# A change to a kernel

A Trainium2 kernel in raw Bass. Each change is traced through the code before it is run; then its result is given, and at the end why.

## The inputs

The reference program's inputs, by name, type and shape:

~~~text
x: float32 [8, 64, 256]
ctx_1024: float32 [8, 1601, 256]
L0_xattn_ln_gamma: float32 [256]
L0_xattn_ln_beta: float32 [256]
L0_xattn_w_q: float32 [256, 1024]
L0_xattn_w_kv: float32 [256, 2048]
L0_xattn_w_out: float32 [1024, 256]
L0_xattn_b_out: float32 [256]
L0_xattn_gate: float32 [1]
L0_attn_Wq: float32 [256, 512]
L0_attn_Wk: float32 [256, 512]
L0_attn_Wv: float32 [256, 512]
L0_attn_Wo: float32 [512, 256]
L0_attn_bo: float32 [256]
L0_ffn_W_router: float32 [256, 8]
L0_ffn_b_router: float32 [8]
L0_ffn_W1: float32 [8, 256, 1024]
L0_ffn_b1: float32 [8, 1024]
L0_ffn_W2: float32 [8, 1024, 256]
L0_ffn_b2: float32 [8, 256]
~~~

## The kernel

This version passes the check below. Parts that the changes do not touch are left out, as marked.

~~~python
from contextlib import ExitStack
import concourse.bass as bass
from concourse import mybir
F32 = mybir.dt.float32
F32R = mybir.dt.float32r
U32 = mybir.dt.uint32
I32 = mybir.dt.int32
ALU = mybir.AluOpType
ACT = mybir.ActivationFunctionType
AX = mybir.AxisListType
P = 128
B, Q, D = 8, 64, 256
S = 1601
H, DH = 16, 64
TOK = B * Q
MT = TOK // P
DT = D // P
TPB = H * Q // P
GT = 4
# ... lines 20 to 33 left out
LH, LD = 8, 64
HID = LH * LD
HP = HID // P
NE, FF = 8, 1024
FT = FF // P
EPS = 1e-5
TK = 2 * P
NOV = 3
NZ = NE - 1 + NOV
NU = NZ + 1
ROWS = NE * TOK
# ... lines 45 to 56 stand in the diff
    g, j = k // SJ, k % SJ
    jobs = []
    if 2 * SJ <= k + UNIT_LEAD < 2 * SJ * B:
        jobs.append(("ctx", k + UNIT_LEAD))
    if j in (1, 4, 7, 10) and GPB <= g + 1 < NG:
        jobs.append(("qk", g + 1, j // 3))
# ... lines 63 to 77 left out
def build(nc, x, ctx_n, ctx_t, gamma, beta, w_q, w_kt, w_v, w_out, b_out, gate, Wq, Wk, Wv, Wo, bo,
          W_router, b_router, W1, b1, W2, b2, out):
    with ExitStack() as es:
        def sb(name, shape, dt=F32):
            return es.enter_context(nc.sbuf_tensor(name, shape, dt))
        def sem(name):
            return es.enter_context(nc.semaphore(name))
# ... lines 85 to 88 left out
        x_sb = sb("x_sb", [P, MT, D])
        ident = sb("ident", [P, P])
# ... lines 91 to 104 left out
        h_hi = sb("h_hi", [P, FT, TOK], F32R)
# ... lines 106 to 111 left out
        h_lo = sb("h_lo", [P, FT, TOK], F32R)
# ... lines 113 to 116 left out
        b1_sb = sb("b1_sb", [P, NE, FT])
        b2_sb = sb("b2_sb", [NE, D])
        eidx = sb("eidx", [P, NE])
# ... lines 120 to 122 left out
        logit = sb("logit", [P, MT, NE])
# ... lines 124 to 131 left out
        gw = sb("gw", [P, MT, NE])
        gwT = sb("gwT", [NE, TOK])
        score_scope = ExitStack()
        def ssb(name, shape):
            return score_scope.enter_context(nc.sbuf_tensor(name, shape, F32R))
# ... lines 137 to 142 left out
        def csb(name, shape):
            return chain_scope.enter_context(nc.sbuf_tensor(name, shape, F32))
# ... lines 145 to 154 left out
        all_ones = csb("all_ones", [P, P])
# ... lines 156 to 159 left out
        def zsb(name, shape, dt=F32):
            return sparse_scope.enter_context(nc.sbuf_tensor(name, shape, dt))
# ... lines 162 to 164 left out
        y_hi = zsb("y_hi", [P, 2, D], F32R)
        y_lo = zsb("y_lo", [P, 2, D], F32R)
        y_w2 = zsb("y_w2", [P, 2, D], F32R)
        place = zsb("place", [P, 2, TOK], F32R)
        at_row = zsb("at_row", [P, MT, P])
        at_col = zsb("at_col", [P, MT])
        rows_col = zsb("rows_col", [P, 2])
# ... lines 172 to 176 left out
        lnT_hi = sb("lnT_hi", [P, DT, TOK], F32R)
        with nc.sbuf_tensor("cmax", [P, 2, GW], F32) as cmax:
            pass
        lnT_lo = sb("lnT_lo", [P, DT, TOK], F32R)
# ... lines 181 to 187 left out
        def lsb(name, shape, dt=F32):
            return loop_scope.enter_context(nc.sbuf_tensor(name, shape, dt))
        cn = lsb("cn", [P, SJ, CNW], F32R)
        pro_scope = ExitStack()
        def psb(name, shape, dt=F32):
            return pro_scope.enter_context(nc.sbuf_tensor(name, shape, dt))
# ... lines 194 to 210 left out
        def tsb(name, shape, dt=F32):
            return tail.enter_context(nc.sbuf_tensor(name, shape, dt))
        w1_hi = tsb("w1_hi", [P, 2, DT, FF], F32R)
        w1_lo = tsb("w1_lo", [P, 2, DT, FF], F32R)
        w2_sp = tsb("w2_sp", [P, 2, FT, 2 * D], F32R)
# ... lines 216 to 219 left out
        cnt = tsb("cnt", [P, MT, NE])
        pos = tsb("pos", [P, MT, NE])
        both = tsb("both", [P, MT, 2, NE])
# ... lines 223 to 228 left out
        overe = tsb("overe", [P, NE])
# ... lines 230 to 235 left out
        sps = es.enter_context(nc.psum_tensor("sps", [P, 2, 512], F32))
        scp = es.enter_context(nc.psum_tensor("scp", [P, GT, 512], F32))
        wps = es.enter_context(nc.psum_tensor("wps", [P, 2, 512], F32))
        trp = [sps[:, 0, :], sps[:, 1, :]]
        up, wp = wps[:, 0, :], wps[:, 1, :]
# ... lines 241 to 291 left out
        chain_dve = [sem(f"chain_dve{m}") for m in range(MT)]
        chain_pool = [sem(f"chain_pool{m}") for m in range(MT)]
        eidx_ok = sem("eidx_ok")
        gates_pe = sem("gates_pe")
        gwT_ok = sem("gwT_ok")
        b2_added = sem("b2_added")
# ... lines 298 to 300 left out
        w_ready = sem("w_ready")
        h_ok = sem("h_ok")
        hf_ok = sem("hf_ok")
        hh_ok = sem("hh_ok")
        hl_ok = sem("hl_ok")
        y_ok = sem("y_ok")
        y_stage = sem("y_stage")
        yc_ok = sem("yc_ok")
# ... lines 309 to 313 left out
        route = sem("route")
        scattered = sem("scattered")
        over_ok = sem("over_ok")
# ... lines 317 to 322 left out
        yb_ok = sem("yb_ok")
# ... lines 324 to 330 left out
        y_hi_ok = sem("y_hi_ok")
        y_lo_ok = sem("y_lo_ok")
# ... lines 333 to 340 left out
        def wait(eng, s, v):
            if not fixed(v):
                eng.wait_ge(s, v)
# ... lines 344 to 351 left out
        def w_quarter(s, part):
            if part < DT:
                return w1_raw[:, s, part, :], w1_hi[:, s, part, :], w1_lo[:, s, part, :]
            fs = slice((part - DT) * FT // 2, (part - DT + 1) * FT // 2)
            return w2_raw[:, s, fs, :], w2_sp[:, s, fs, 0:D], w2_sp[:, s, fs, D:2 * D]
        xT_hi = lnT_hi[:].rearrange("p t (r q) -> p r t q", r=2)
        xT_lo = lnT_lo[:].rearrange("p t (r q) -> p r t q", r=2)
        def unit_done(w):
            return 16 if w == 0 else 16 + FT * w
        def low_count(w):
            return 4 * (w + 1)
        def b1_unit(w, f):
# ... lines 364 to 387 stand in the diff
                slot = job[1] % 2
                cols = slice(job[2] * P, (job[2] + 1) * P)
                return raw[:, r, :, :], qk_hi[:, slot, :, cols], qk_lo[:, slot, :, cols]
            j = job[1] % SJ
            w = P if j < SJ - 1 else SL
            if job[1] // SJ % 2 == 0:
                cols = slice(P * j, P * j + w)
                return raw[:, r, :, 0:w], ct_hi[:, :, cols], ct_lo[:, :, cols]
            return (raw[0:w, r, :, :].rearrange("p t f -> p (t f)"), cn[0:w, j, 0:D], cn[0:w, j, D + 2:CNW])
        def may_split(eng, job, i):
            r = JOB_NO[shift(job, 1 if not isinstance(i, int) else i)] % RR
            eng.wait_ge(raw_in[r], linear(i, lambda q: (JOB_NO[shift(job, q)] // RR + 1) * 16))
            if job[0] == "qk":
                wait(eng, scores_ok, linear(i, lambda q: (shift(job, q)[1] - 1) * SJ))
            elif job[1] // SJ % 2 == 0:
                wait(eng, scores_ok, linear(i, lambda q: shift(job, q)[1] - SJ + 1))
            else:
                wait(eng, pv_ok, linear(i, lambda q: shift(job, q)[1] - 2 * SJ + 1))
        block = es.enter_context(nc.Block())
        @block.sync
        def _(sp):
            for m in range(MT):
                sp.dma_start(x_sb[:, m, :], x[P * m:P * (m + 1), :]).then_inc(x_in, 16)
# ... lines 411 to 414 left out
            def load_ctx_t(count, r, b, j):
                wait(sp, split_ok, count)
                w = P if j < SJ - 1 else SL
                src = ctx_t[b, :, P * j:P * j + w].rearrange("(t p) s -> p t s", p=P)
                sp.dma_start(raw[:, r, :, 0:w], src).then_inc(raw_in[r], 16)
            ctx_rows = ctx_n.rearrange("b s d -> (b s) d")
            def load_ctx(count, r, b, j):
                wait(sp, split_ok, count)
                w = P if j < SJ - 1 else SL
                sp.dma_start(raw[0:w, r, :, :].rearrange("p t f -> p (t f)"),
                             ctx_rows[bass.ds(b * S + P * j, w), :]).then_inc(raw_in[r], 16)
            def load_qk(count, r, n):
                wait(sp, split_ok, count)
# ... lines 428 to 450 left out
            def load_weights():
# ... lines 452 to 459 left out
                sp.dma_start(b1_sb[:], b1).then_inc(tw_in, 16)
                sp.dma_start(b2_sb[:], b2).then_inc(tw_in, 16)
# ... lines 462 to 528 left out
            for m in range(MT):
                sp.wait_ge(placed_ok, m + 1)
                sp.dma_start(out[P * m:P * (m + 1), :], x_sb[:, m, :]).then_inc(stored, 16)
            sp.wait_ge(stored, 16 * MT)
        @block.gpsimd
        def _(pool):
# ... lines 535 to 545 left out
            for j in range(SJ):
                last = pool.memset(cn[:, j, D:D + 2].bitcast(F32), 1.0)
            last.then_inc(ones_ok, 1)
            pool.iota(eidx[:], pattern=[[1, NE]], base=0, channel_multiplier=0,
                      allow_small_or_imprecise_dtypes=True).then_inc(eidx_ok, 1)
            def split(src, hi, lo, hi_count, done):
# ... lines 552 to 554 left out
                pool.tensor_tensor(hi, src, z.broadcast_to(tuple(src.shape)), ALU.add).then_inc(split_hi, 1)
                pool.wait_ge(split_hi, hi_count + 1)
                pool.tensor_tensor(lo, src, hi.bitcast(F32), ALU.subtract).then_inc(done, 1)
# ... lines 558 to 571 left out
            def chain_rstd(m, which):
                pool.wait_ge(chain_dve[m], DVE_NO[("eps1", "eps2")[which - 1]])
                pool.tensor_tensor(rstd[:, m:m + 1], mv[:, m, 1:2], mhalf[:], ALU.pow).then_inc(chain_pool[m], 1)
            def low_weights(w, part):
                raw_w, hi, lo = w_quarter(w % 2, part)
                pool.wait_ge(whi_ok, w * 4 + part + 1)
                if w >= 2:
                    pool.tensor_tensor(lo, raw_w, hi.bitcast(F32), ALU.subtract).then_inc(w_ready, 1)
                    return
                for c in range(FF // D):
                    cs = (slice(None), slice(c * D, (c + 1) * D)) if part < DT else (slice(None), c)
                    ins = pool.tensor_tensor(lo[cs], raw_w[cs], hi[cs].bitcast(F32), ALU.subtract)
                ins.then_inc(w_ready, 1)
            def scatter(m):
                if m == 0:
                    pool.wait_ge(zeroed, 16 * 2 * ZROWS)
                pool.wait_ge(route, ROUTE_NO["slot_b" if m == MT - 1 else "slot_a"])
                pool.wait_ge(chain_dve[m], DVE_NO["ln2"])
                for j in range(2):
                    pool.indirect_dma_start(
                        xg_dram, bass.IndirectOffsetOnAxis(slot_i[:, m, j:j + 1], 0),
                        xln[:, m, :], None).then_inc(scattered, 16)
            def gather(m):
                for j in range(2):
                    pool.indirect_dma_start(
                        ytok[:, m, j, :], None, yg_dram,
                        bass.IndirectOffsetOnAxis(slot_i[:, m, j:j + 1], 0)).then_inc(gathered[m], 16)
            pool.wait_ge(scores_ok, NSLOT)
            link(pool.memset(all_ones[:], 1.0))
            pool.affine_select(out=before_it[:], in_=all_ones[:], compare_op=ALU.is_gt, fill=0.0, base=0,
                               pattern=[[1, P]], channel_multiplier=-1).then_inc(mats_ok, 1)
            for m, which in ((0, 1), (1, 1), (0, 2), (2, 1), (1, 2), (3, 1), (2, 2)):
                chain_rstd(m, which)
            pool.wait_ge(mbc_ok, NG)
            pool.iota(trio[:], pattern=[[1, NE], [-1, NE]], base=1, channel_multiplier=0,
# ... lines 607 to 619 stand in the diff
                    low_weights(w, part)
                if w == 2:
                    pool.iota(rows_col[:], pattern=[[P, 2]], base=0, channel_multiplier=1,
                              allow_small_or_imprecise_dtypes=True).then_inc(rows_ok, 1)
            for i in range(2):
                pool.wait_ge(yg_out[i], 16 * ((NZ - i) // 2))
# ... lines 626 to 628 left out
        def _(act):
            act.wait_ge(var_ok, 1)
            act.activation(sd[:], mv[:, :, 1], ACT.Sqrt).then_inc(sd_ok, 1)
            def q_high(t):
                act.wait_ge(pro_q, t + 1)
                act.activation(qT_hi[:, t, :], q_bank(t), ACT.Copy, scale=float(DH) ** -0.5).then_inc(pro_qh, 1)
# ... lines 635 to 663 left out
            def exps(i, u):
# ... lines 665 to 669 left out
                wait(act, pv_ok, linear(i, lambda q: q * PASS + u - PR + 1))
                act.activation(pt_hi[0:rows(j), r, :], p, ACT.Copy).then_inc(hi_ok, 1)
            def take_ut(i, u):
                for x in range(2):
                    act.wait_ge(ut_ok, linear(i, lambda q: (q * (PASS // SJ) + u // SJ - 2) * 2 + x + 1))
                    if x == 0:
                        wait(act, wv_ok, linear(i, lambda q: q * (PASS // SJ) + u // SJ - 2))
# ... lines 677 to 699 left out
            def chain(m, o):
                r, bank = m % 2, chain_bank(m)
                def after_pe(name):
                    act.wait_ge(chain_pe[m], PE_NO[name])
                def after_dve(name):
                    act.wait_ge(chain_dve[m], DVE_NO[name])
# ... lines 706 to 712 left out
                elif o == 5:
# ... lines 714 to 716 left out
                    act.activation(v_sb[:, r, :], bank, ACT.Copy).then_inc(chain_act[m], 1)
                elif o == 6:
                    after_pe("KT")
                    act.activation(kn[:, r, :], bank, ACT.Copy).then_inc(chain_act[m], 1)
# ... lines 721 to 728 left out
                elif o == 13:
                    after_pe("T2")
                    ps = bank[:, 0:D].rearrange("p (t q) -> p t q", q=P)
                    if m == 0:
                        act.wait_ge(split_ok, len(JOBS))
                    act.activation(lnT_hi[:, :, m * P:(m + 1) * P], ps, ACT.Copy).then_inc(chain_act[m], 1)
                    act.activation(lnT[:, r, :, :], ps, ACT.Copy).then_inc(chain_act[m], 1)
                elif o == 15:
                    after_dve("diff")
                    act.activation(texp[:, m:m + 1], tdiff[:, m:m + 1], ACT.Exp).then_inc(chain_act[m], 1)
            def high_weights(w, part):
                s = w % 2
                raw_w, hi, _ = w_quarter(s, part)
                act.wait_ge(w1_in[s] if part < DT else w2_in[s], 16 * (w // 2 + 1))
# ... lines 743 to 752 stand in the diff
                for m in chains_in(k, 1):
                    chain(m, k - CHAIN_AT[m])
                if k < DRAIN:
                    slot(0, k, k)
                for m in chains_in(k, 0):
                    chain(m, k - CHAIN_AT[m])
                if k - W_HI_AT in range(4):
# ... lines 760 to 781 stand in the diff
                if z >= 2:
                    act.wait_ge(yg_out[z % 2], 16 * (z // 2))
                b0 = 2 * (z % 2)
                act.activation(ybuf[:, z % 2, :, :], scp[:, b0:b0 + 2, 0:D], ACT.Copy).then_inc(ya_ok, 1)
            def relu_z(z, f):
                p = z + 2
                act.wait_ge(h_ok, p * FT + (f + 1))
                act.activation(hbank(f)[:, 0:TK], hbank(f)[:, 0:TK], ACT.Relu,
                               bias=b1_unit(z + 1, f)).then_inc(hf_ok, 1)
            take_xt(0)
            for z in range(NZ):
# ... lines 793 to 801 left out
            b0 = 2 * ((NZ - 1) % 2)
            for a in range(2):
                act.wait_ge(y_ok, unit_done(NZ - 1) + (a + 1) * FT // 2)
                act.activation(y_hi[:, a, :], scp[:, b0 + a, 0:D], ACT.Copy).then_inc(y_hi_ok, 1)
            for a in range(2):
                act.wait_ge(y_lo_ok, a + 1)
                act.activation(y_w2[:, a, :], scp[:, b0 + a, D:2 * D], ACT.Copy).then_inc(y_w2_ok, 1)
        @block.vector
        def _(dve):
# ... lines 811 to 817 left out
            for m in range(MT):
                dve.wait_ge(dve_step, collected[m])
                last = step(dve.bn_aggr(mv[:, m, :], stats[:, m, :]))
            dve.wait_ge(dve_step, last)
            dve.tensor_scalar(mv[:, :, 1], mv[:, :, 1], 1.0 + EPS, EPS + EPS * EPS, ALU.mult, ALU.add).then_inc(var_ok, 1)
            dve.wait_ge(sd_ok, 1)
            dve.wait_ge(dve_step, step(dve.reciprocal(rstd[:], sd[:])))
            for m in range(MT):
                dve.tensor_scalar(xn[:, m, :], x_sb[:, m, :], mv[:, m, 0:1], rstd[:, m:m + 1],
                                  ALU.subtract, ALU.mult).then_inc(xn_ok, 1)
            dve.wait_ge(small_in, 32)
            for dt in range(DT):
                dve.wait_ge(pro_tr, dt + 1)
                dve.tensor_scalar(xnT[:, dt, :], trp[dt], gamma_c[:, dt:dt + 1], beta_c[:, dt:dt + 1],
                                  ALU.mult, ALU.add).then_inc(pro_trc, 1)
            def q_low(t):
                dve.wait_ge(pro_qh, t + 1)
                dve.scalar_tensor_tensor(out=qT_lo[:, t, :], in0=q_bank(t), scalar=float(DH) ** -0.5,
                                         in1=qT_hi[:, t, :].bitcast(F32), op0=ALU.mult,
                                         op1=ALU.subtract).then_inc(pro_ql, 1)
            def take_qk(t):
                if t >= STAGED:
                    dve.wait_ge(qk_out[t % STAGED], 16 * (t // STAGED))
                for dt in range(DT):
                    dve.wait_ge(pro_k, DT * t + dt + 1)
                    dve.tensor_copy(stage[t % STAGED][:, :, dt * P + Q:(dt + 1) * P],
                                    scp[:, 2 * dt + 1, :].rearrange("p (b q) -> p b q", q=Q)).then_inc(pro_kc_dve, 1)
            def first_low(t):
                dve.wait_ge(first_hi, t + 1)
                dve.tensor_tensor(first_qk(qk_lo, t), first_stage(t), first_qk(qk_hi, t).bitcast(F32),
                                  ALU.subtract).then_inc(first_lo, 1)
            for t in range(GT):
# ... lines 850 to 852 left out
                dve.tensor_tensor(wkt_lo[:, ts_, :], wkt_sb[:, ts_, :], wkt_hi[:, ts_, :].bitcast(F32),
                                  ALU.subtract).then_inc(wkt_lo_ok, 1)
# ... lines 855 to 867 left out
            def running_max(i, u):
                j, par = u % SJ, u // SJ % 2
                dve.wait_ge(out_ok, linear(i, lambda q: q * PASS + u + 1))
                src = sps[0:rows(j), u % 2, :]
# ... lines 872 to 928 left out
            def chain(m, o):
                r, bank = m % 2, chain_bank(m)
# ... lines 931 to 1019 left out
                elif o == 15:
                    after_act("exp_diff")
                    done(dve.tensor_scalar(tsum[:, m:m + 1], texp[:, m:m + 1], 1.0, None, ALU.add))
# ... lines 1023 to 1025 left out
                    done(dve.tensor_tensor(tw[:, m, 1:2], tw[:, m, 0:1], texp[:, m:m + 1], ALU.mult))
                    after("w1")
                    done(dve.tensor_scalar(gw[:, m, :], eidx[:], topf[:, m, 0:1], tw[:, m, 0:1],
                                           ALU.is_equal, ALU.mult))
                    done(dve.tensor_scalar(sel[:, m, :], eidx[:], topf[:, m, 1:2], tw[:, m, 1:2],
                                           ALU.is_equal, ALU.mult))
                    after("sel")
                    done(dve.tensor_tensor(gw[:, m, :], gw[:, m, :], sel[:, m, :], ALU.add))
                    done(dve.scalar_tensor_tensor(out=tw2[:, m, :], in0=topf[:, m, :], scalar=0.0, in1=tw[:, m, :],
# ... lines 1035 to 1060 stand in the diff
                if k < DRAIN:
                    slot(0, k, k)
                for m in chains_in(k, 0):
                    chain(m, k - CHAIN_AT[m])
            def routes(m0, m1, x):
# ... lines 1066 to 1072 stand in the diff
                after("pos")
                dve.tensor_tensor(both[:, m0:m1, :, :], onehot[:, m0:m1, :, :],
                                  pos[:, m0:m1, :].unsqueeze(2).broadcast_to((P, n, 2, NE)), ALU.mult).then_inc(route, 1)
                after("both")
                dve.tensor_reduce(slotf[:, m0:m1, :], both[:, m0:m1, :, :], AX.X, ALU.add).then_inc(route, 1)
                after("sum")
                dve.tensor_copy(slot_i[:, m0:m1, :], slotf[:, m0:m1, :]).then_inc(route, 1)
            for n in range(2 * FT):
                if n < FT:
# ... lines 1082 to 1088 stand in the diff
                ins.then_inc(over_ok, 1)
            def after_over(name):
# ... lines 1091 to 1097 stand in the diff
                                               scalar=0.0, in1=tri[:], op0=ALU.is_gt, op1=ALU.mult))
            after_over("counted")
            over_done(dve.tensor_reduce(overi[:], counted[:], AX.X, ALU.add))
            after_over("overi")
            for i in range(NOV):
                over_done(dve.scalar_tensor_tensor(out=pick[:, i, :], in0=overi[:], scalar=float(i + 1), in1=overe[:],
                                                   op0=ALU.is_equal, op1=ALU.mult))
            after_over("pick2")
# ... lines 1106 to 1130 stand in the diff
                dve.wait_ge(y_ok, p * FT + (f + 1 - FT))
                dve.tensor_copy(h_hi[:, f, 0:TK], hbank(f)[:, 0:TK]).then_inc(hh_ok, 1)
                dve.wait_ge(hh_ok, p * FT + (f + 1))
                dve.tensor_tensor(h_lo[:, f, 0:TK], hbank(f)[:, 0:TK], h_hi[:, f, 0:TK].bitcast(F32),
# ... lines 1135 to 1141 stand in the diff
                dve.wait_ge(ya_ok, z + 1)
                dve.tensor_tensor(ybuf[:, z % 2, :, :], ybuf[:, z % 2, :, :], scp[:, b0:b0 + 2, D:2 * D],
                                  ALU.add).then_inc(yb_ok, 1)
            def spread_places():
                e = NE - 1
                dve.tensor_scalar(at_col[:], pos[:, :, e], float(1 - e * TOK), None, ALU.add).then_inc(at_ok, 1)
                dve.wait_ge(at_ok, 1)
                dve.tensor_tensor(at_col[:], at_col[:], cnt[:, :, e], ALU.mult).then_inc(at_ok, 1)
                dve.wait_ge(at_ok, 2)
                dve.tensor_scalar(at_col[:], at_col[:], -1.0, None, ALU.add).then_inc(at_ok, 1)
                dve.wait_ge(at_ok, 3)
                dve.tensor_copy(at_row[:], at_col[:].unsqueeze(2).broadcast_to((P, MT, P))).then_inc(at_ok, 1)
            def make_place(z):
# ... lines 1155 to 1186 stand in the diff
                dve.scalar_tensor_tensor(out=x_sb[:, m, :], in0=hbank(m)[:, 0:D], scalar=gw[:, m, NE - 1:NE],
                                         in1=x_sb[:, m, :], op0=ALU.mult, op1=ALU.add).then_inc(placed_ok, 1)
        @block.tensor
        def _(pe):
            pe.wait_ge(ident_ok, 1)
            for m in range(MT):
                pe.wait_ge(xn_ok, m + 1)
                for dt in range(DT):
                    ins = pe.transpose(trp[dt][:, m * P:(m + 1) * P], xn[:, m, dt * P:(dt + 1) * P], ident[:])
# ... lines 1196 to 1226 left out
            def scores(i, u):
# ... lines 1228 to 1238 left out
                wait(pe, out_ok, linear(i, lambda q: q * PASS + u - 1))
                wait(pe, max_ok, linear(i, lambda q: q * PASS + u - 1))
# ... lines 1241 to 1248 left out
            def times_context(i, u):
# ... lines 1250 to 1253 left out
                for t in range(GT):
# ... lines 1255 to 1257 left out
                    if j == 0:
                        wait(pe, u_ok, linear(i, lambda q: (q * (PASS // SJ) + u // SJ - 1) * GT + t + 1))
# ... lines 1260 to 1326 left out
            def chain(m, o):
                r, bank = m % 2, chain_bank(m)
# ... lines 1329 to 1335 left out
                if o == 0:
# ... lines 1337 to 1340 left out
                    else:
                        pe.wait_ge(chain_dve[m - 2], DVE_NO["logit"])
# ... lines 1343 to 1378 left out
                elif o in (8, 9):
# ... lines 1380 to 1385 left out
                    for t in range(HP):
                        for hr in head_rows:
                            h = slice(t * P + hr.start, t * P + hr.stop)
                            n0 = (b * HP + t) * LD
# ... lines 1390 to 1400 left out
                elif o == 11:
                    after_act("lo_T")
                    for t in range(HP):
                        ins = pe.matmul(bank[:, 0:D], lo_T[:, r, t, :], wo_sb[:, t, :],
                                        start=t == 0, stop=t == HP - 1)
                    done(ins)
                elif o == 13:
                    after_dve("ln2")
                    for dt in range(DT):
                        ins = pe.transpose(bank[:, dt * P:(dt + 1) * P], xln[:, m, dt * P:(dt + 1) * P], ident[:])
                    done(ins)
                elif o == 14:
                    after_act("lnT2")
                    after_dve("lnT_lo")
                    for dt in range(DT):
# ... lines 1416 to 1450 stand in the diff
            def first_ranks():
                pe.wait_ge(mats_ok, 1)
                for m in range(MT - 1):
                    pe.wait_ge(chain_dve[m], DVE_NO["cnt"])
                    ins = rank(m)
                ins.then_inc(rank_ok, 1)
            def last_rank():
# ... lines 1458 to 1464 stand in the diff
                    chain(m, k - CHAIN_AT[m])
                if k < DRAIN:
                    slot(0, k, k)
                for m in chains_in(k, 0):
# ... lines 1469 to 1527 stand in the diff
                    pe.wait_ge(w_ready, low_count(z) + DT)
                    pe.wait_ge(xt_lo_ok, z + 1)
                pe.wait_ge(hl_ok, (z + 2) * FT + (f - 3))
                n = 0
                for dt in range(DT):
                    for w, v in ((w1_hi, xT_hi), (w1_hi, xT_lo), (w1_lo, xT_hi)):
                        ins = pe.matmul(hbank(f)[:, 0:TK], w[:, (z + 1) % 2, dt, f * P:(f + 1) * P],
                                        v[:, z % 2, dt, :], start=n == 0, stop=n == 5)
                        n += 1
                ins.then_inc(h_ok, 1)
# ... lines 1538 to 1543 stand in the diff
                s = (z + 1) % 2
                for a in range(2):
                    b = 2 * (z % 2) + a
                    ms = slice(a * P, (a + 1) * P)
                    pe.matmul(scp[:, b, :], h_hi[:, f, ms], w2_sp[:, s, f, :], start=f == 0, stop=False)
# ... lines 1549 to 1562 stand in the diff
                        y_z(z, f)
            z, s = NZ - 1, NZ % 2
            pe.wait_ge(w_ready, low_count(z + 1))
            pe.wait_ge(yb_ok, z - 1)
            for a in range(2):
                b = 2 * (z % 2) + a
                ms = slice(a * P, (a + 1) * P)
                for f in range(FT):
                    if a == 0:
                        pe.wait_ge(hl_ok, (z + 2) * FT + (f + 1))
                    pe.matmul(scp[:, b, :], h_hi[:, f, ms], w2_sp[:, s, f, :], start=f == 0, stop=False)
                    ins = pe.matmul(scp[:, b, 0:D], h_lo[:, f, ms], w2_sp[:, s, f, 0:D],
                                    start=False, stop=f == FT - 1)
                ins.then_inc(y_ok, FT // 2)
# ... lines 1577 to 1591 left out
DVE_NO = number("o+b x1 stats1 aggr1 eps1 ln1 kmax ksub qmax qsub ksum krec kmul qsum qrec qmul cbd "
                "y+b x2 stats2 aggr2 eps2 ln2 lnT_lo logit top diff index topf oh0 oh1 cnt 1+e w0 w1 gw0 sel gw tw2")
ROUTE_NO = number("pos_a both_a sum_a slot_a pos_b both_b sum_b slot_b")
OVER_NO = number("tri overe counted overi pick0 pick1 pick2 unitf unit")
# ... lines 1596 to 1630 left out
~~~

## The check

Each version is built for the chip and then run in the instruction-level simulator with its race detector on. The run must end, and the outputs must be finite and agree with the reference within bounds. A version can fail by a data race, a semaphore race, a deadlock, NaN or inf, wrong values, a read of memory that it has not written, or a refusal by the build. The simulator fills memory that was never written with NaN and refuses most reads of bytes that still belong to an earlier tile.

## Change 1, to the kernel above

~~~diff
--- before.py
+++ after.py
@@ -45,12 +45,14 @@
 ZERO_AT = 2 * SJ + 3
 ZROWS = ROWS // P
 PLACE_AT = NZ - 4
+GATES_AT = 2
 UNITS = [("of", e) for e in range(NE - 1)] + [("over", i) for i in range(NOV)] + [("of", NE - 1)]
 DRAIN = (NG + 1) * SJ + V_O + 1
 CHAIN_AT = [NSLOT, NSLOT + 5, NSLOT + 15, DRAIN]
 CHAIN_LEN = 16
 SPREAD = CHAIN_AT[2] + CHAIN_LEN
-LAST = dict(zip((2, 4, 6, 7, 8, 11, 12, 14), range(SPREAD - DRAIN, CHAIN_LEN - 1)))
+LAST = dict(zip((1, 2, 4, 5, 6, 11, 13), range(SPREAD - DRAIN, CHAIN_LEN - 1)))
+HALF = MT // 2
 W_HI_AT = SPREAD - 5
 UNIT_LEAD = 6
 def slot_jobs(k):
@@ -364,24 +366,15 @@
             kind, n = UNITS[w]
             return b1_sb[:, n, f:f + 1] if kind == "of" else b1_over[:, n, f:f + 1]
         def h_cols(p):
-            if not isinstance(p, int) or p >= 2:
-                return slice(0, TOK)
-            return (slice(0, (MT - 1) * P), slice((MT - 1) * P, TOK))[p]
-        def small_h(f):
-            return slice((f % (FT // 2)) * P, (f % (FT // 2) + 1) * P)
+            return slice(p * TK, (p + 1) * TK)
         def tiles(p):
-            if not isinstance(p, int) or p >= 2:
-                return range(MT)
-            return (range(MT - 1), range(MT - 1, MT))[p]
-        def tile_no(p, m):
-            return m if isinstance(p, int) and p < 2 else (p - 1) * MT + m
+            return range(p * HALF, (p + 1) * HALF)
         def hbank(f):
-            return [trp[0], trp[1], up, wp][f % 4]
-        def b1_ap(i, s, f):
-            if isinstance(i, int):
-                e = i * 2 + s
-                return b1_sb[:, e, f:f + 1]
-            return b1_sb[:].rearrange("p e f -> p (e f)")[:, bass.ds(i * (2 * FT) + (s * FT + f), 1)]
+            return [trp[1], up, wp, trp[0]][f % 4]
+        def x_bank(z):
+            return hbank(3) if z == 0 else scp[:, 2 * (z % 2), :]
+        def spare(z):
+            return scp[:, 2 * ((z + 1) % 2) + 1, :]
         def split_views(job, i):
             r = JOB_NO[shift(job, 1 if not isinstance(i, int) else i)] % RR
             if job[0] == "qk":
@@ -607,13 +600,13 @@
                       allow_small_or_imprecise_dtypes=True).then_inc(mats_ok, 1)
             for part in range(4):
                 low_weights(0, part)
+            scatter(0)
+            chain_rstd(3, 2)
+            for m in range(1, MT - 1):
+                scatter(m)
             low_weights(1, 0)
-            chain_rstd(3, 2)
-            for m in range(MT - 1):
-                scatter(m)
-            low_weights(1, 1)
             scatter(MT - 1)
-            for part in range(2, 4):
+            for part in range(1, 4):
                 low_weights(1, part)
             for w in range(2, NU):
                 for part in range(4):
@@ -743,10 +736,10 @@
                 if w >= 2:
                     act.wait_ge(y_ok, unit_done(w - 2))
                 act.activation(hi, raw_w, ACT.Copy).then_inc(whi_ok, 1)
-            def relu(i, s, p, f):
-                c = h_cols(p)
+            def relu(p, f):
                 act.wait_ge(h_ok, p * FT + (f + 1))
-                act.activation(hbank(f)[:, c], hbank(f)[:, c], ACT.Relu, bias=b1_ap(i, s, f)).then_inc(hf_ok, 1)
+                act.activation(hbank(f)[:, 0:TK], hbank(f)[:, 0:TK], ACT.Relu,
+                               bias=b1_sb[:, 0, f:f + 1]).then_inc(hf_ok, 1)
             act.wait_ge(tw_in, 16 * NTW)
             act.activation(tg[:, 1:2], tg[:, 0:1], ACT.Tanh).then_inc(tanh_ok, 1)
             for k in range(NSLOT, SPREAD):
@@ -760,22 +753,18 @@
                     high_weights(0, k - W_HI_AT)
             for n in range(2 * FT):
                 if n < FT:
-                    relu(0, 0, 0, n)
+                    relu(0, n)
                 if n in LAST:
                     chain(MT - 1, LAST[n])
                 if n % 4 == 2:
                     high_weights(1, n // 4)
             chain(MT - 1, 15)
             for f in range(FT):
-                x = f // (FT // 2)
-                if f % (FT // 2) == 0:
-                    act.wait_ge(h_ok, FT + (x + 1) * (FT // 2))
-                act.activation(hbank(x)[:, small_h(f)], hbank(x)[:, small_h(f)], ACT.Relu,
-                               bias=b1_ap(0, 0, f)).then_inc(hf_ok, 1)
+                relu(1, f)
             def take_xt(z):
                 act.wait_ge(xt_pe, z + 1)
                 act.wait_ge(h_ok, FT * max(2, z + 1))
-                act.activation(xT_hi[:, z % 2, :, :], scp[:, 2 * (z % 2), :].rearrange("p (t q) -> p t q", t=DT),
+                act.activation(xT_hi[:, z % 2, :, :], x_bank(z).rearrange("p (t q) -> p t q", t=DT),
                                ACT.Copy).then_inc(xt_hi_ok, 1)
             def take_y(z):
                 act.wait_ge(y_ok, unit_done(z + 1))
@@ -1035,26 +1024,19 @@
                                                   op0=ALU.is_gt, op1=ALU.mult))
             dve.wait_ge(tanh_ok, 1)
             dve.wait_ge(eidx_ok, 1)
-            def gate_ap(i, s, m):
-                if isinstance(i, int):
-                    return gw[:, m, i * 2 + s:i * 2 + s + 1]
-                return gw[:].rearrange("p m e -> p (m e)")[:, bass.ds(i * 2 + (m * NE + s), 1)]
             def split_h(p, f):
-                c = h_cols(p)
                 dve.wait_ge(hf_ok, p * FT + (f + 1))
-                wait(dve, y_ok, p * FT + (f + 1 - FT))
-                dve.tensor_copy(h_hi[:, f, c], hbank(f)[:, c]).then_inc(hh_ok, 1)
+                dve.tensor_copy(h_hi[:, f, h_cols(p)], hbank(f)[:, 0:TK]).then_inc(hh_ok, 1)
                 dve.wait_ge(hh_ok, p * FT + (f + 1))
-                dve.tensor_tensor(h_lo[:, f, c], hbank(f)[:, c], h_hi[:, f, c].bitcast(F32),
+                dve.tensor_tensor(h_lo[:, f, h_cols(p)], hbank(f)[:, 0:TK], h_hi[:, f, h_cols(p)].bitcast(F32),
                                   ALU.subtract).then_inc(hl_ok, 1)
-            def add_y(i, s, p, last=False):
-                for m in tiles(p):
-                    dve.wait_ge(y_ok, p * FT + (m + 1) * FT // MT if last else (p + 1) * FT)
-                    dve.scalar_tensor_tensor(out=x_sb[:, m, :], in0=scp[:, m, 0:D], scalar=gate_ap(i, s, m),
-                                             in1=x_sb[:, m, :], op0=ALU.mult, op1=ALU.add).then_inc(y_stage, 1)
-                    dve.wait_ge(y_stage, tile_no(p, m) + 1)
-                    dve.scalar_tensor_tensor(out=x_sb[:, m, :], in0=scp[:, m, D:2 * D], scalar=gate_ap(i, s, m),
-                                             in1=x_sb[:, m, :], op0=ALU.mult, op1=ALU.add).then_inc(yc_ok, 1)
+            def add_y(m):
+                dve.wait_ge(y_ok, (m // HALF + 1) * FT)
+                dve.scalar_tensor_tensor(out=x_sb[:, m, :], in0=scp[:, m, 0:D], scalar=gw[:, m, 0:1],
+                                         in1=x_sb[:, m, :], op0=ALU.mult, op1=ALU.add).then_inc(y_stage, 1)
+                dve.wait_ge(y_stage, m + 1)
+                dve.scalar_tensor_tensor(out=x_sb[:, m, :], in0=scp[:, m, D:2 * D], scalar=gw[:, m, 0:1],
+                                         in1=x_sb[:, m, :], op0=ALU.mult, op1=ALU.add).then_inc(yc_ok, 1)
             for k in range(NSLOT, SPREAD):
                 for m in chains_in(k, 1):
                     chain(m, k - CHAIN_AT[m])
@@ -1066,7 +1048,7 @@
                 def after(name):
                     dve.wait_ge(route, ROUTE_NO[f"{name}_{x}"])
                 n = m1 - m0
-                bank = (scp[:, 0, :] if m0 == 0 else hbank(2))[:, 0:n * NE].rearrange("p (m e) -> p m e", e=NE)
+                bank = scp[:, 0 if m0 == 0 else MT - 1, 0:n * NE].rearrange("p (m e) -> p m e", e=NE)
                 dve.wait_ge(rank_ok, 1 if m0 == 0 else 2)
                 dve.scalar_tensor_tensor(out=pos[:, m0:m1, :], in0=eidx[:].unsqueeze(1).broadcast_to((P, n, NE)),
                                          scalar=float(TOK), in1=bank, op0=ALU.mult, op1=ALU.add).then_inc(route, 1)
@@ -1082,7 +1064,7 @@
                     split_h(0, n)
                 if n in LAST:
                     chain(MT - 1, LAST[n])
-                if n == 5:
+                if n == 3:
                     routes(0, MT - 1, "a")
             routes(MT - 1, MT, "b")
             def over_done(ins):
@@ -1091,7 +1073,7 @@
                 dve.wait_ge(over_ok, OVER_NO[name])
             dve.wait_ge(mats_ok, 2)
             over_done(dve.tensor_scalar(tri[:], trio[:], 0.0, None, ALU.is_gt))
-            over_done(dve.scalar_tensor_tensor(out=overe[:], in0=hbank(2)[:, NE:2 * NE], scalar=float(TK), in1=eidx[:],
+            over_done(dve.scalar_tensor_tensor(out=overe[:], in0=scp[:, MT - 1, NE:2 * NE], scalar=float(TK), in1=eidx[:],
                                                op0=ALU.is_gt, op1=ALU.mult))
             after_over("overe")
             over_done(dve.scalar_tensor_tensor(out=counted[:], in0=overe[:].unsqueeze(1).broadcast_to((P, NE, NE)),
@@ -1106,25 +1088,17 @@
             over_done(dve.tensor_reduce(unit_f[:], pick[:], AX.X, ALU.add))
             after_over("unitf")
             over_done(dve.tensor_copy(unit_i[:], unit_f[:]))
-            for x in range(2):
-                dve.wait_ge(hf_ok, FT + (x + 1) * (FT // 2))
-                fs, c = slice(x * (FT // 2), (x + 1) * (FT // 2)), h_cols(1)
-                src = hbank(x).rearrange("p (f q) -> p f q", q=P)
-                dve.tensor_copy(h_hi[:, fs, c], src).then_inc(hh_ok, FT // 2)
-                dve.wait_ge(hh_ok, FT + (x + 1) * (FT // 2))
-                dve.tensor_tensor(h_lo[:, fs, c], src, h_hi[:, fs, c].bitcast(F32),
-                                  ALU.subtract).then_inc(hl_ok, FT // 2)
+            for f in range(FT):
+                split_h(1, f)
             chain(MT - 1, 15)
-            dve.wait_ge(gates_pe, 1)
-            dve.tensor_copy(gwT[:], hbank(3)[0:NE, :]).then_inc(gwT_ok, 1)
-            add_y(0, 0, 0)
-            dve.wait_ge(gates_pe, 2)
-            dve.wait_ge(yc_ok, MT - 1)
-            for x in range(2):
+            def take_gates():
+                dve.wait_ge(gates_pe, 1)
+                dve.tensor_copy(gwT[:], spare(GATES_AT)[0:NE, :]).then_inc(gwT_ok, 1)
+            def add_b2(x):
+                dve.wait_ge(gates_pe, x + 2)
                 dve.tensor_tensor(x_sb[:, 2 * x:2 * x + 2, :], x_sb[:, 2 * x:2 * x + 2, :],
-                                  hbank(2 + x).rearrange("p (m d) -> p m d", d=D), ALU.add).then_inc(b2_added, 1)
-            dve.wait_ge(b2_added, 2)
-            add_y(0, 0, 1)
+                                  spare(GATES_AT + 1 + x).rearrange("p (m d) -> p m d", d=D),
+                                  ALU.add).then_inc(b2_added, 1)
             def split_z(z, f):
                 p = z + 2
                 dve.wait_ge(hf_ok, p * FT + (f + 1))
@@ -1135,7 +1109,7 @@
                                   ALU.subtract).then_inc(hl_ok, 1)
             def xt_low(z):
                 dve.wait_ge(xt_hi_ok, z + 1)
-                dve.tensor_tensor(xT_lo[:, z % 2, :, :], scp[:, 2 * (z % 2), :].rearrange("p (t q) -> p t q", t=DT),
+                dve.tensor_tensor(xT_lo[:, z % 2, :, :], x_bank(z).rearrange("p (t q) -> p t q", t=DT),
                                   xT_hi[:, z % 2, :, :].bitcast(F32), ALU.subtract).then_inc(xt_lo_ok, 1)
             def finish_y(z):
                 b0 = 2 * (z % 2)
@@ -1155,32 +1129,48 @@
                 dve.wait_ge(at_pe, 1)
                 dve.wait_ge(rows_ok, 1)
                 for a in range(2):
-                    dve.tensor_scalar(place[:, a, :], scp[:, 2 * ((z + 1) % 2) + 1, :], rows_col[:, a:a + 1], None,
+                    dve.tensor_scalar(place[:, a, :], spare(z), rows_col[:, a:a + 1], None,
                                       ALU.is_equal).then_inc(place_ok, 1)
-            xt_low(0)
-            for z in range(NZ):
-                for f in range(FT):
-                    split_z(z, f)
-                if z + 1 < NZ:
-                    xt_low(z + 1)
-                    if z == PLACE_AT:
-                        make_place(z)
-                    finish_y(z)
-                if z == PLACE_AT - 1:
-                    spread_places()
-            dve.wait_ge(yc_ok, MT)
-            b0 = 2 * ((NZ - 1) % 2)
-            for a in range(2):
-                dve.wait_ge(y_hi_ok, a + 1)
-                dve.tensor_tensor(y_lo[:, a, :], scp[:, b0 + a, 0:D], y_hi[:, a, :].bitcast(F32),
-                                  ALU.subtract).then_inc(y_lo_ok, 1)
-            for m in range(MT):
+            def add_gathered(m):
                 dve.wait_ge(gathered[m], 32)
                 for j in range(2):
                     if j == 1:
                         dve.wait_ge(add_ok, 2 * m + 1)
                     dve.scalar_tensor_tensor(out=x_sb[:, m, :], in0=ytok[:, m, j, :], scalar=tw2[:, m, j:j + 1],
                                              in1=x_sb[:, m, :], op0=ALU.mult, op1=ALU.add).then_inc(add_ok, 1)
+            b0 = 2 * ((NZ - 1) % 2)
+            def last_low(a):
+                dve.wait_ge(y_hi_ok, a + 1)
+                dve.tensor_tensor(y_lo[:, a, :], scp[:, b0 + a, 0:D], y_hi[:, a, :].bitcast(F32),
+                                  ALU.subtract).then_inc(y_lo_ok, 1)
+            xt_low(0)
+            for m in tiles(0):
+                add_y(m)
+            for z in range(NZ):
+                for f in range(FT):
+                    split_z(z, f)
+                    if z == 0 and f in (2, 5):
+                        add_y(HALF + f // 3)
+                if z + 1 < NZ:
+                    xt_low(z + 1)
+                    if z == GATES_AT:
+                        take_gates()
+                    if z - GATES_AT - 1 in range(2):
+                        if z == GATES_AT + 1:
+                            dve.wait_ge(yc_ok, MT)
+                        add_b2(z - GATES_AT - 1)
+                    if z == PLACE_AT:
+                        make_place(z)
+                    finish_y(z)
+                if z == PLACE_AT - 1:
+                    spread_places()
+            dve.wait_ge(b2_added, 2)
+            for m in range(HALF):
+                add_gathered(m)
+            last_low(0)
+            add_gathered(HALF)
+            last_low(1)
+            add_gathered(HALF + 1)
             for m in range(MT):
                 dve.wait_ge(comb_ok, m + 1)
                 dve.wait_ge(add_ok, 2 * (m + 1))
@@ -1416,35 +1406,36 @@
                         ins = pe.matmul(bank[:, 0:NE], lnT[:, r, dt, :], wr_sb[:, dt, :],
                                         start=dt == 0, stop=dt == DT - 1)
                     done(ins)
-            def h_tile(s, p, f, e):
+            def h_tile(p, f):
                 if f == 0:
-                    pe.wait_ge(w_ready, e * 4 + DT)
-                if isinstance(p, int) and p == 0:
-                    if f == 0:
-                        for m in tiles(0):
-                            pe.wait_ge(chain_dve[m], DVE_NO["logit"])
+                    pe.wait_ge(w_ready, DT)
+                    for m in tiles(p):
+                        pe.wait_ge(chain_dve[m], DVE_NO["logit"])
+                if p == 0 and f == 3:
+                    pe.wait_ge(chain_dve[2], DVE_NO["logit"])
                 wait(pe, hl_ok, p * FT + (f - 3))
-                c, n = h_cols(p), 0
+                n = 0
                 for dt in range(DT):
                     for w, v in ((w1_hi, lnT_hi), (w1_hi, lnT_lo), (w1_lo, lnT_hi)):
-                        ins = pe.matmul(hbank(f)[:, c], w[:, s, dt, f * P:(f + 1) * P], v[:, dt, c],
+                        ins = pe.matmul(hbank(f)[:, 0:TK], w[:, 0, dt, f * P:(f + 1) * P], v[:, dt, h_cols(p)],
                                         start=n == 0, stop=n == 5)
                         n += 1
                 ins.then_inc(h_ok, 1)
-            def y_tile(s, p, f, e):
+            def y_tile(p, f):
                 if f == 0:
-                    pe.wait_ge(w_ready, (e + 1) * 4)
+                    pe.wait_ge(w_ready, 4)
+                    pe.wait_ge(route, ROUTE_NO["pos_a" if p == 0 else "pos_b"])
+                    if p == 1:
+                        pe.wait_ge(over_ok, OVER_NO["overe"])
                 pe.wait_ge(hl_ok, p * FT + (f + 1))
                 for m in tiles(p):
-                    if f == 0 and not (isinstance(p, int) and p < 2):
-                        wait(pe, yc_ok, tile_no(p, m) - (MT - 1))
                     ms = slice(m * P, (m + 1) * P)
-                    pe.matmul(scp[:, m, :], h_hi[:, f, ms], w2_sp[:, s, f, :], start=f == 0, stop=False)
-                    ins = pe.matmul(scp[:, m, 0:D], h_lo[:, f, ms], w2_sp[:, s, f, 0:D],
+                    pe.matmul(scp[:, m, :], h_hi[:, f, ms], w2_sp[:, 0, f, :], start=f == 0, stop=False)
+                    ins = pe.matmul(scp[:, m, 0:D], h_lo[:, f, ms], w2_sp[:, 0, f, 0:D],
                                     start=False, stop=f == FT - 1)
                 ins.then_inc(y_ok, 1)
             def rank(m):
-                bank = scp[:, 0, m * NE:(m + 1) * NE] if m < MT - 1 else hbank(2)[:, 0:NE]
+                bank = scp[:, 0, m * NE:(m + 1) * NE] if m < MT - 1 else scp[:, MT - 1, 0:NE]
                 for before in range(m):
                     pe.matmul(bank, all_ones[:], cnt[:, before, :], start=before == 0, stop=False)
                 return pe.matmul(bank, before_it[:], cnt[:, m, :], start=m == 0, stop=True)
@@ -1458,7 +1449,7 @@
                 pe.wait_ge(chain_dve[MT - 1], DVE_NO["cnt"])
                 rank(MT - 1)
                 for m in range(MT):
-                    ins = pe.matmul(hbank(2)[:, NE:2 * NE], all_ones[:], cnt[:, m, :], start=m == 0, stop=m == MT - 1)
+                    ins = pe.matmul(scp[:, MT - 1, NE:2 * NE], all_ones[:], cnt[:, m, :], start=m == 0, stop=m == MT - 1)
                 ins.then_inc(rank_ok, 1)
             for k in range(NSLOT, SPREAD):
                 for m in chains_in(k, 1):
@@ -1469,59 +1460,48 @@
                     chain(m, k - CHAIN_AT[m])
             for n in range(2 * FT):
                 if n < FT:
-                    h_tile(0, 0, n, 0)
+                    h_tile(0, n)
                 else:
-                    if n == FT:
-                        pe.wait_ge(route, ROUTE_NO["pos_a"])
-                    y_tile(0, 0, n - FT, 0)
+                    y_tile(0, n - FT)
                 if n in LAST:
                     chain(MT - 1, LAST[n])
-                if n == 2:
+                if n == 1:
                     first_ranks()
-            pe.wait_ge(hl_ok, FT)
-            pe.wait_ge(chain_dve[MT - 1], DVE_NO["lnT_lo"])
+            last_rank()
             for f in range(FT):
-                c, n = h_cols(1), 0
-                for dt in range(DT):
-                    for w, v in ((w1_hi, lnT_hi), (w1_hi, lnT_lo), (w1_lo, lnT_hi)):
-                        ins = pe.matmul(hbank(f // (FT // 2))[:, small_h(f)], w[:, 0, dt, f * P:(f + 1) * P],
-                                        v[:, dt, c], start=n == 0, stop=n == 5)
-                        n += 1
-                if f % (FT // 2) == FT // 2 - 1:
-                    ins.then_inc(h_ok, FT // 2)
-                if f == FT // 2 - 1:
-                    last_rank()
-            pe.wait_ge(chain_dve[MT - 1], DVE_NO["logit"])
-            for f in range(FT):
-                y_tile(0, 1, f, 0)
-            pe.wait_ge(chain_dve[MT - 1], DVE_NO["gw"])
-            for m in range(MT):
-                ins = pe.transpose(hbank(3)[0:NE, m * P:(m + 1) * P], gw[:, m, :], ident[:])
-            ins.then_inc(gates_pe, 1)
-            pe.wait_ge(over_ok, OVER_NO["overe"])
-            pe.wait_ge(route, ROUTE_NO["pos_b"])
-            pe.wait_ge(gwT_ok, 1)
-            for m in range(MT):
-                ins = pe.matmul(hbank(2 + m // 2)[:, m % 2 * D:(m % 2 + 1) * D], gwT[:, m * P:(m + 1) * P], b2_sb[:],
-                                start=True, stop=True)
-            ins.then_inc(gates_pe, 1)
+                h_tile(1, f)
+            def transpose_gates(z):
+                pe.wait_ge(chain_dve[MT - 1], DVE_NO["gw"])
+                pe.wait_ge(yb_ok, z)
+                for m in range(MT):
+                    ins = pe.transpose(spare(z)[0:NE, m * P:(m + 1) * P], gw[:, m, :], ident[:])
+                ins.then_inc(gates_pe, 1)
+            def times_b2(z, x):
+                pe.wait_ge(gwT_ok, 1)
+                pe.wait_ge(yb_ok, z)
+                for m in (2 * x, 2 * x + 1):
+                    ins = pe.matmul(spare(z)[:, m % 2 * D:(m % 2 + 1) * D], gwT[:, m * P:(m + 1) * P], b2_sb[:],
+                                    start=True, stop=True)
+                ins.then_inc(gates_pe, 1)
             def transpose_x(z):
                 pe.wait_ge(xg_in[z % 2], 16 * (z // 2 + 1))
-                if z < 2:
-                    pe.wait_ge(yc_ok, 2 * (z + 1))
+                if z == 0:
+                    pe.wait_ge(hl_ok, 2 * FT)
+                elif z == 1:
+                    pe.wait_ge(yc_ok, HALF + 1)
                 else:
                     pe.wait_ge(yb_ok, z - 1)
                 for dt in range(DT):
                     for a in range(2):
                         n0 = (dt * 2 + a) * P
-                        ins = pe.transpose(scp[:, 2 * (z % 2), n0:n0 + P],
+                        ins = pe.transpose(x_bank(z)[:, n0:n0 + P],
                                            xg_sb[:, z % 2, a, dt * P:(dt + 1) * P], ident[:])
                 ins.then_inc(xt_pe, 1)
             def transpose_places(z):
                 pe.wait_ge(at_ok, 4)
                 pe.wait_ge(yb_ok, z)
                 for m in range(MT):
-                    ins = pe.transpose(scp[:, 2 * ((z + 1) % 2) + 1, m * P:(m + 1) * P], at_row[:, m, :], ident[:])
+                    ins = pe.transpose(spare(z)[:, m * P:(m + 1) * P], at_row[:, m, :], ident[:])
                 ins.then_inc(at_pe, 1)
             def h_z(z, f):
                 if f == 0:
@@ -1538,6 +1518,12 @@
             def y_z(z, f):
                 if f == 0:
                     pe.wait_ge(w_ready, low_count(z + 1))
+                    if z < 2:
+                        pe.wait_ge(yc_ok, HALF * (z + 1))
+                    if z == GATES_AT + 1:
+                        pe.wait_ge(gwT_ok, 1)
+                    if z - GATES_AT - 2 in range(2):
+                        pe.wait_ge(b2_added, z - GATES_AT - 1)
                     if z == PLACE_AT + 1:
                         pe.wait_ge(place_ok, 2)
                 pe.wait_ge(hl_ok, (z + 2) * FT + (f + 1))
@@ -1549,14 +1535,19 @@
                     ins = pe.matmul(scp[:, b, 0:D], h_lo[:, f, ms], w2_sp[:, s, f, 0:D],
                                     start=False, stop=f == FT - 1)
                 ins.then_inc(y_ok, 1)
-            transpose_x(0)
+            for f in range(FT):
+                y_tile(1, f)
+                if f == FT // 2:
+                    transpose_x(0)
             for z in range(NZ):
                 for f in range(FT):
-                    if z == 0 and f == 2:
-                        pe.wait_ge(b2_added, 2)
                     h_z(z, f)
                 if z + 1 < NZ:
                     transpose_x(z + 1)
+                    if z == GATES_AT:
+                        transpose_gates(z)
+                    if z - GATES_AT - 1 in range(2):
+                        times_b2(z, z - GATES_AT - 1)
                     if z == PLACE_AT:
                         transpose_places(z)
                     for f in range(FT):
~~~

### Trace

1. Hunks in order.
- Constants: `GATES_AT = 2`, `HALF = 2`; `LAST` goes from eight keys to seven.
- Helpers: `h_cols(p)` is 0:256 or 256:512; `tiles(p)` is {0,1} or {2,3}; `hbank` becomes trp1, up, wp, trp0; `x_bank` and `spare` are new.
- Pool: `scatter(0)` moves ahead of `chain_rstd(3, 2)`; `scatter(3)` follows `low_weights(1, 0)`.
- ACT: `relu(p, f)` is 256 wide for both halves; `take_xt` reads `x_bank`.
- DVE: `split_h` loses its y_ok wait; `add_y(m)`; routes a at n == 3; ranks b and overe read scp bank 3; gates and b2 move to z = 2, 3, 4; the tail is interleaved.
- PE: `h_tile`, `y_tile`, `rank` and `last_rank` change banks; `transpose_x(0)` moves inside the `y_tile(1, f)` loop; `transpose_gates` and `times_b2` are new, as are waits in `y_z`.

2. Does `LAST` still reach chain step 14? `range(SPREAD - DRAIN, CHAIN_LEN - 1)` ends at 14. `SPREAD` is NSLOT+31. `pool.wait_ge(scores_ok, NSLOT)` suggests NSLOT = 16·13 = 208, so DRAIN = 222+V_O and the start is 17−V_O. V_O is left out. With start 8 or later, seven keys suffice (1→8, 2→9, 4→10, 5→11, 6→12, 11→13, 13→14) and the old eighth key was spare. With start 7, step 14 would be lost and logit would never come. The gap from 6 to 11 would then lie between ln2 work and T2, which fits the later `chain_rstd(3, 2)`. The printed lines do not settle it; it stays a residual risk.

3. Totals. h_ok, hf_ok, hh_ok and hl_ok each receive 8+8 = 16 before z = 0, as before. y_ok receives 16 too, so `unit_done(0)` = 16 still holds. yc_ok ends at 4, b2_added at 2, and gates_pe at 3 (waits 1, 2, 3).

4. First half. PE `h_tile(0, 0)` waits for logits 0 and 1; f = 3 (trp0) waits for logit 2. `h_tile(0, 4)` waits hl_ok ≥ 1, when the split has read hbank(0); f = 7 waits ≥ 4. Could up or wp have a reader formerly covered by logit 2? `chain_bank` is left out. The f == 3 wait fits chain 2 living in trp0. The chain 3 steps already run on PE consume the attention output, so no printed line leaves up or wp with a reader.

5. Which bank has chain 3? The old code ran its steps while all four h banks were in use and while `y_tile` wrote scp 0..2, so it must be scp 3. New `y_tile(0)` writes only scp 0 and 1, so chain 3 is undisturbed.

6. Ranks. `first_ranks` at n = 1 writes scp 0; DVE reads it at n = 3 in routes a. `y_tile(0, 0)` waits `pos_a` before overwriting. `last_rank` waits chain 3's `cnt`, later than logit's read of scp 3. It writes columns 0:8, then 8:16 with a new start flag. That start clears bits, not data (the Trainium skill, PSUM page), and the first group is finished, so its values stay. `y_tile(1, 0)` waits `pos_b` and `overe`, the two readers of those columns.

7. Does Pool deadlock? `scatter(0)` waits route 4, which DVE produces at n = 3. Only then does `chain_rstd(3, 2)` feed ln2. DVE has by n = 3 run only the keys 1 and 2, the second LAST step at most. PE's step 11 (`wo_sb`) must precede x2, eps2 and ln2, so a start of 8 puts DVE no further than step 9. Routes a therefore needs nothing of that rstd. `scatter(3)` needs route 8, which follows `last_rank`; `low_weights(1, 1..3)` is then needed on PE first by `h_z(0)` (w_ready 6) and `y_z(0)` (8). No cycle.

8. Second half. `h_tile(1, 0)` waits logits 2 and 3. The y_ok wait dropped from `split_h` concerned h_hi reuse: p = 1 now writes columns 256:512, which `y_tile(0)` never reads. `split_z(0, f)` keeps y_ok ≥ 9+f, and PE issue order puts both halves' reads of f before that count.

9. `transpose_x(0)` sits after `y_tile(1, 4)`. It writes trp0 after hl_ok ≥ 16, so every split of hbank(3) is over. Could hl_ok 16 depend on later PE work? DVE splits need ACT relus, which need `h_tile(1)`, all issued earlier. `take_xt(0)` needs h_ok 16, protecting lnT_hi columns 0:256. `xt_low(0)` follows, and `h_z(0, 0)` waits xt_lo_ok 1, ahead of `h_z(0, 3)` writing trp0. xg_in[0] comes from SP lines left out. If SP waited there for y_ok 16 it would jam, but nothing printed shows that.

10. `add_y`. m = 0, 1 wait y_ok 8; m = 2, 3 run in z = 0 at f = 2 and f = 5 (5 // 3 = 1) with y_ok 16. Is gw[:, 3] visible to the DVE itself? The Trainium skill says DRAIN does not make a same-engine read-after-write safe. However, DVE waits on `y_stage` and on hh_ok 17..22, incremented by DVE instructions issued after the gw write on a strict FIFO engine. y_stage goes 1, 2, 3, 4 in order.

11. scp reuse. `y_z(0)` (banks 0, 1) waits yc_ok 2. `transpose_x(1)` (bank 2) waits yc_ok 3, the read of m = 2. `y_z(1)` (banks 2, 3) waits 4. `transpose_x(2)` (bank 0) waits yb_ok 1. While `add_y(3)` reads bank 3, PE may use only 0, 1 and 2.

12. Gates.
- z = 2: spare is scp 3, written after yb_ok 2, that is, after `finish_y(1)`. DVE copies it; `y_z(2)` writes 0 and 1; `y_z(3)` waits gwT_ok.
- z = 3: spare is scp 1, after yb_ok 3; `add_b2(0)` reads it; `y_z(4)` waits b2_added 1.
- z = 4: spare is scp 3, after yb_ok 4; `y_z(5)` waits b2_added 2.
- `transpose_x(4)` and `transpose_x(5)` use scp 0 and 2, never the spare.
- `make_place` at z = 6 uses scp 3, after yb_ok 6.

On DVE each take comes before `finish_y(z)`, while PE issues the matching transpose or matmul before `y_z(z)`, needing only `finish_y(z-1)`. No cycle. gw, gwT and b2_sb come from `sb`, so they still exist.

13. x_sb. `add_b2(0)` follows yc_ok 4; `add_gathered` follows b2_added 2. The interleaved tail puts `add_gathered(0)` and `(1)` before `last_low(0)`. Pool's gathers need yg_out 80 and 64, which are the stores of z = 0..8. Those depend on `finish_y(8)`, not on y_lo, so Pool cannot wait on DVE there. add_ok still runs 1..8 in order, and `b0` is 2, the bank pair of z = 9.

14. New operands: gwT is copied by DVE from PSUM partitions 0:8; the PE output stays within one 512-column bank; no GpSimd instruction gains a PSUM operand. No printed line calls a removed helper.

15. Weighing: nothing printed yields a fault. The riskiest new access is `transpose_x(0)` into trp0, closed by `pe.wait_ge(hl_ok, 2 * FT)` before it and xt_lo_ok after it. Residual doubt is the hidden V_O behind `LAST` and the hidden SP order; either would show as a hang. The forecast is a pass.

Verdict before the run: it passes the check (chance of passing: 80 in 100).

### Result

The version passed the check.

## Why change 1 passed

A near version failed with a data race:

~~~text
PsumBankConflict: PSUM bank conflict (core 0): PE WRITE(sps) and the earlier DVE READ(sps) both use PSUM bank 0, partitions 0-31, and nothing orders them: the earlier instruction is DVE instruction #923 and engine PE is only synchronized with DVE instructions through #922.
Prior Instruction I-6491 : DVE TensorTensor wait:S[chain_pe2]>=13 out=[dt.float32@logit_set+16:[[32, 128], [1, 8]]] in=[dt.float32@sps_set:[[1024, 128], [1, 8]], dt.float32@br_b_set:[[8, 128], [1, 8]]] op=AluOpType.add  update:S[chain_dve2]++1
[cut]
~~~

From that version to this one:

~~~diff
--- before.py
+++ after.py
@@ -371,5 +371,5 @@
             return range(p * HALF, (p + 1) * HALF)
         def hbank(f):
-            return [trp[0], trp[1], up, wp][f % 4]
+            return [trp[1], up, wp, trp[0]][f % 4]
         def x_bank(z):
             return hbank(3) if z == 0 else scp[:, 2 * (z % 2), :]
@@ -1412,4 +1412,6 @@
                     for m in tiles(p):
                         pe.wait_ge(chain_dve[m], DVE_NO["logit"])
+                if p == 0 and f == 3:
+                    pe.wait_ge(chain_dve[2], DVE_NO["logit"])
                 wait(pe, hl_ok, p * FT + (f - 3))
                 n = 0
~~~

The easiest place to break was bank `sps` 0, which is `trp[0]`. In the near version `hbank(0)` was `trp[0]`, so `h_tile(0, 0)` wrote it after waiting only for the logits of `tiles(0)`, chains 0 and 1. Chain 2's logit is read from there, with nothing ordering the two: the message names DVE #923, a TensorTensor add of `sps_set` and `br_b_set` that increments `chain_dve2`, and a PE write to bank 0 synchronized with DVE only through #922. The message does not print the PE instruction; it is likely the first matmul of `h_tile(0, 0)`.

This version moves `trp[0]` to the last place in `[trp[1], up, wp, trp[0]][f % 4]`, so the first `h_tile` write to it is at f = 3. Just before that write stands `pe.wait_ge(chain_dve[2], DVE_NO["logit"])`, the count that the reading instruction itself raises. The kernel before the change was protected because its `tiles(0)` was `range(MT - 1)`, which included chain 2.

The rule is in the PSUM skill page: two engines on one bank and quadrant must be ordered by a semaphore. The message applies it.

On a chip. No chip run of this version is shown, and a pass in the simulator leaves that open.

The trace in hindsight. The forecast was right. Step 4 decided it: the f == 3 wait, read as a sign that chain 2 lives in trp0; the near run confirms the bank. Step 4's "no printed line leaves up or wp with a reader" rested on `chain_bank`, left out.

Step 7's "the second LAST step at most" holds: `n in LAST` stands before `if n == 3`, and keys 1 and 2 give exactly two steps. Its "start of 8" is a guess at V_O.

Steps 2 and 7 rested on V_O, step 9 on SP lines, step 5 on an inferred bank. The pass settles for this run that `LAST` reaches its needed step and SP does not jam.

To carry over. When a change shrinks the set of tiles that a wait loop covers, check which PSUM banks the dropped tiles' readers still hold, and that the first matmul into each such bank is ordered after that reader, for example by a wait for its own count or for that of a later compute instruction of the same engine.
